# A change to a kernel

A Trainium2 kernel in Tile. Each change is traced through the code before it is run; then its result is given, and at the end why.

## The reference

~~~python
import numpy as np
import jax
import jax.numpy as jnp
def _softmax(x, axis=-1):
    return jax.nn.softmax(x, axis=axis)
def _gelu(x):
    return jax.nn.gelu(x, approximate=True)
def _silu(x):
    return jax.nn.silu(x)
def _sigmoid(x):
    return jax.nn.sigmoid(x)
def _layernorm(x, axis=-1, eps=1e-05):
    m = jnp.mean(x, axis=axis, keepdims=True)
    v = jnp.var(x, axis=axis, keepdims=True)
    return (x - m) / jnp.sqrt(v + eps)
def _scatter_add(tgt, idx, src, axis=0):
    return tgt.at[idx].add(src)
def _segment_sum(src, seg, n):
    return jax.ops.segment_sum(src, seg, n)
kernel_name = 'mk_gnn_preln_d1_gnn_r16_510f3c'
def setup_inputs(seed: int=0):
    np.random.seed(seed)
    _w = jnp.asarray
    def _rec_inputs():
        import jax
        import jax.numpy as jnp
        _gk = jax.random.key(seed)
        x = -0.000202 + 1 * jax.random.normal(jax.random.fold_in(_gk, 1), (6250, 128), jnp.float32)
        _s = jax.random.randint(jax.random.fold_in(_gk, 2), (100000,), 0, 6250, jnp.int32)
        _d = jax.random.randint(jax.random.fold_in(_gk, 3), (100000,), 0, 6250, jnp.int32)
        _loop = jnp.arange(6250, dtype=jnp.int32)
        src = jnp.concatenate([_s, _d, _loop])
        dst = jnp.concatenate([_d, _s, _loop])
        _o = jnp.argsort(dst, stable=True)
        src = src[_o]
        dst = dst[_o]
        return (x, src, dst)
    x, src, dst = _rec_inputs()
    def _L0_gnn_setup():
        import jax, jax.numpy as jnp
        import numpy as np
        N = 3125
        E = 50000
        IN_C, HID_C, OUT_C = (128, 256, 128)
        EPS = 1e-05
        def _lin_params(key, out_f, in_f, bias=True):
            kw, kb = jax.random.split(key)
            bound = 1.0 / np.sqrt(in_f)
            W = jax.random.uniform(kw, (out_f, in_f), jnp.float32, -bound, bound)
            if bias:
                b = jax.random.uniform(kb, (out_f,), jnp.float32, -bound, bound)
                return (W, b)
            return (W, None)
        def _mean_agg(x, src, dst, n):
            msg_sum = jax.ops.segment_sum(x[src], dst, num_segments=n)
            cnt = jax.ops.segment_sum(jnp.ones((src.shape[0], 1), x.dtype), dst, num_segments=n)
            return msg_sum / jnp.maximum(cnt, 1.0)
        def _sage_conv(x, src, dst, Wl, bl, Wr):
            agg = _mean_agg(x, src, dst, x.shape[0])
            out = agg @ Wl.T + bl + x @ Wr.T
            return out
        def _batch_norm(x, gamma, beta):
            mu = jnp.mean(x, axis=0)
            var = jnp.mean(jnp.square(x - mu), axis=0)
            return (x - mu) * jax.lax.rsqrt(var + EPS) * gamma + beta
        key = jax.random.key(seed)
        ks = jax.random.split(key, 12)
        x = jax.random.normal(ks[0], (N, IN_C), jnp.float32)
        edge_index = jax.random.randint(ks[1], (2, E), 0, N, dtype=jnp.int64)
        Wl0, bl0 = _lin_params(ks[2], HID_C, IN_C)
        Wr0, _ = _lin_params(ks[3], HID_C, IN_C, bias=False)
        Wl1, bl1 = _lin_params(ks[4], HID_C, HID_C)
        Wr1, _ = _lin_params(ks[5], HID_C, HID_C, bias=False)
        Wl2, bl2 = _lin_params(ks[6], OUT_C, HID_C)
        Wr2, _ = _lin_params(ks[7], OUT_C, HID_C, bias=False)
        gamma0 = jnp.ones((HID_C,), jnp.float32)
        beta0 = jnp.zeros((HID_C,), jnp.float32)
        gamma1 = jnp.ones((HID_C,), jnp.float32)
        beta1 = jnp.zeros((HID_C,), jnp.float32)
        return {'x': x, 'edge_index': edge_index, 'Wl0': Wl0, 'bl0': bl0, 'Wr0': Wr0, 'gamma0': gamma0, 'beta0': beta0, 'Wl1': Wl1, 'bl1': bl1, 'Wr1': Wr1, 'gamma1': gamma1, 'beta1': beta1, 'Wl2': Wl2, 'bl2': bl2, 'Wr2': Wr2}
    _L0_gnn_all = _L0_gnn_setup()
    _L0_gnn_in = {k: v for k, v in _L0_gnn_all.items() if k in ('Wl0', 'bl0', 'Wr0', 'gamma0', 'beta0', 'Wl1', 'bl1', 'Wr1', 'gamma1', 'beta1', 'Wl2', 'bl2', 'Wr2')}
    del _L0_gnn_all
    return {'x': x, 'src': src, 'dst': dst, 'L0_gnn_Wl0': _L0_gnn_in['Wl0'], 'L0_gnn_bl0': _L0_gnn_in['bl0'], 'L0_gnn_Wr0': _L0_gnn_in['Wr0'], 'L0_gnn_gamma0': _L0_gnn_in['gamma0'], 'L0_gnn_beta0': _L0_gnn_in['beta0'], 'L0_gnn_Wl1': _L0_gnn_in['Wl1'], 'L0_gnn_bl1': _L0_gnn_in['bl1'], 'L0_gnn_Wr1': _L0_gnn_in['Wr1'], 'L0_gnn_gamma1': _L0_gnn_in['gamma1'], 'L0_gnn_beta1': _L0_gnn_in['beta1'], 'L0_gnn_Wl2': _L0_gnn_in['Wl2'], 'L0_gnn_bl2': _L0_gnn_in['bl2'], 'L0_gnn_Wr2': _L0_gnn_in['Wr2']}
def reference(x, src, dst, L0_gnn_Wl0, L0_gnn_bl0, L0_gnn_Wr0, L0_gnn_gamma0, L0_gnn_beta0, L0_gnn_Wl1, L0_gnn_bl1, L0_gnn_Wr1, L0_gnn_gamma1, L0_gnn_beta1, L0_gnn_Wl2, L0_gnn_bl2, L0_gnn_Wr2):
    import jax
    import jax.numpy as jnp
    def _L0_gnn_ref(x, edge_index, Wl0, bl0, Wr0, gamma0, beta0, Wl1, bl1, Wr1, gamma1, beta1, Wl2, bl2, Wr2):
        import jax, jax.numpy as jnp
        import numpy as np
        N = 3125
        E = 50000
        IN_C, HID_C, OUT_C = (128, 256, 128)
        EPS = 1e-05
        def _lin_params(key, out_f, in_f, bias=True):
            kw, kb = jax.random.split(key)
            bound = 1.0 / np.sqrt(in_f)
            W = jax.random.uniform(kw, (out_f, in_f), jnp.float32, -bound, bound)
            if bias:
                b = jax.random.uniform(kb, (out_f,), jnp.float32, -bound, bound)
                return (W, b)
            return (W, None)
        def _mean_agg(x, src, dst, n):
            msg_sum = jax.ops.segment_sum(x[src], dst, num_segments=n)
            cnt = jax.ops.segment_sum(jnp.ones((src.shape[0], 1), x.dtype), dst, num_segments=n)
            return msg_sum / jnp.maximum(cnt, 1.0)
        def _sage_conv(x, src, dst, Wl, bl, Wr):
            agg = _mean_agg(x, src, dst, x.shape[0])
            out = agg @ Wl.T + bl + x @ Wr.T
            return out
        def _batch_norm(x, gamma, beta):
            mu = jnp.mean(x, axis=0)
            var = jnp.mean(jnp.square(x - mu), axis=0)
            return (x - mu) * jax.lax.rsqrt(var + EPS) * gamma + beta
        src, dst = (edge_index[0], edge_index[1])
        h = _sage_conv(x, src, dst, Wl0, bl0, Wr0)
        h = jax.nn.relu(_batch_norm(h, gamma0, beta0))
        h = _sage_conv(h, src, dst, Wl1, bl1, Wr1)
        h = jax.nn.relu(_batch_norm(h, gamma1, beta1))
        h = _sage_conv(h, src, dst, Wl2, bl2, Wr2)
        return jax.nn.log_softmax(h, axis=-1)
    edge_index = jnp.stack([src, dst])
    h = jnp.maximum(_layernorm(x, axis=-1), 0.0)
    x = x + _L0_gnn_ref(h, edge_index, L0_gnn_Wl0, L0_gnn_bl0, L0_gnn_Wr0, L0_gnn_gamma0, L0_gnn_beta0, L0_gnn_Wl1, L0_gnn_bl1, L0_gnn_Wr1, L0_gnn_gamma1, L0_gnn_beta1, L0_gnn_Wl2, L0_gnn_bl2, L0_gnn_Wr2)
    return x
_drawn_inputs = setup_inputs
def setup_inputs(seed=0):
    import zlib
    import numpy as np
    out = dict(_drawn_inputs(seed))
    spreads = {'L0_gnn_gamma0': (1.0, 0.6),
     'L0_gnn_beta0': (0.0, 0.8),
     'L0_gnn_gamma1': (1.0, 0.6),
     'L0_gnn_beta1': (0.0, 0.8)}
    factors = {'L0_gnn_Wl0': 3.239,
     'L0_gnn_bl0': 8.0,
     'L0_gnn_Wl1': 3.851,
     'L0_gnn_bl1': 8.0,
     'L0_gnn_bl2': 8.0}
    for name, (base, spread) in spreads.items():
        noise = np.random.default_rng([zlib.crc32(name.encode()), seed]).standard_normal(out[name].shape)
        drawn = base * np.exp(spread * noise) if base else spread * noise
        out[name] = jnp.asarray(drawn.astype(out[name].dtype))
    for name, factor in factors.items():
        out[name] = (out[name] * factor).astype(out[name].dtype)
    return out
~~~

## The kernel

This version passes the check below. Parts that the changes do not touch are left out, as marked.

~~~python
from contextlib import ExitStack
import concourse.bass as bass
import concourse.tile as tile
from concourse import mybir
from concourse.masks import make_identity
from concourse._compat import with_exitstack
F32 = mybir.dt.float32
I32 = mybir.dt.int32
AF = mybir.ActivationFunctionType
ALU = mybir.AluOpType
AX = mybir.AxisListType
PSUM = bass.MemoryType.PSUM
DRAM = bass.MemoryType.DRAM
P = 128
N = 6250
E = 206250
NB = (N + P - 1) // P
NP = NB * P
TAIL = N - (NB - 1) * P
EP, EC = 125, 1650
CPG = 2
GE = CPG * P
NG = (E + NB * (GE - 1)) // GE
NCH = NG * CPG
EMPTY = 255
LB = 14
EPS = 1e-5
# ... lines 28 to 34 stand in the diff
    src,
    dst,
    wl0,
    wr0,
    wl1,
    wr1,
    w2,
    bl0,
    bl1,
    bl2,
    gamma0,
    beta0,
    gamma1,
    beta1,
    out,
):
    nc = tc.nc
    const = ctx.enter_context(tc.tile_pool(name="const", bufs=1))
    dram = ctx.enter_context(tc.tile_pool(name="dram", bufs=1, space=DRAM))
    ps_tr = ctx.enter_context(tc.tile_pool(name="ps_tr", bufs=2, space=PSUM))
    ps_lin = ctx.enter_context(tc.tile_pool(name="ps_lin", bufs=3, space=PSUM))
    ps_agg = ctx.enter_context(tc.tile_pool(name="ps_agg", bufs=3, space=PSUM))
    slots = dram.tile([P * NCH, 1], I32, name="slots")
    table0 = dram.tile([NP, 128], F32, name="table0")
    table1 = dram.tile([NP, 256], F32, name="table1")
    table2 = dram.tile([NP, 128], F32, name="table2")
    slots_pc = slots.rearrange("(p c) o -> p (c o)", p=P)
    ident = const.tile([P, P], F32, name="ident")
    make_identity(nc, ident)
    ones = const.tile([P, P], F32, name="ones")
    nc.vector.memset(ones, 1.0)
    iota_i = const.tile([P, P], I32, name="iota_i")
    nc.gpsimd.iota(iota_i, pattern=[[1, P]], base=0, channel_multiplier=0)
    iota = const.tile([P, P], F32, name="iota")
    nc.vector.tensor_copy(iota, iota_i)
    part_i = const.tile([P, 1], I32, name="part_i")
    nc.gpsimd.iota(part_i, pattern=[[0, 1]], base=0, channel_multiplier=1)
    part = const.tile([P, 1], F32, name="part")
    nc.vector.tensor_copy(part, part_i)
    before = const.tile([P, P], F32, name="before")
    nc.vector.tensor_scalar(before, iota, part, None, op0=ALU.is_gt)
    idx = const.tile([P, NCH], I32, name="idx")
    words = const.tile([P, NCH], I32, name="words")
    lo = const.tile([P, NCH], F32, name="lo")
    gbin = const.tile([1, NG], I32, name="gbin")
    rcnt = const.tile([P, NB], F32, name="rcnt")
    x_sb = const.tile([P, NB, 128], F32, name="x_sb")
    hT = const.tile([P, 2, NP], F32, name="hT")
    wl0_sb = const.tile([P, 256], F32, name="wl0_sb")
    wr0_sb = const.tile([P, 256], F32, name="wr0_sb")
    wl1_sb = const.tile([P, 2, 256], F32, name="wl1_sb")
    wr1_sb = const.tile([P, 2, 256], F32, name="wr1_sb")
    w2_sb = const.tile([P, 2, 256], F32, name="w2_sb")
    vec = {}
    for name, ap in (("bl0", bl0), ("bl1", bl1), ("gamma0", gamma0), ("beta0", beta0),
                     ("gamma1", gamma1), ("beta1", beta1)):
        vec[name] = const.tile([P, 2], F32, name=f"v_{name}")
    bl2_b = const.tile([P, 128], F32, name="bl2_b")
    def load_rest():
        nc.sync.dma_start(x_sb[:, :NB - 1, :], x[:(NB - 1) * P, :].rearrange("(b p) f -> p b f", p=P))
        nc.vector.memset(x_sb[:, NB - 1, :], 0.0)
        nc.sync.dma_start(x_sb[:TAIL, NB - 1, :], x[(NB - 1) * P:, :])
        nc.scalar.dma_start(wl0_sb, wl0)
        nc.scalar.dma_start(wr0_sb, wr0)
        nc.scalar.dma_start(wl1_sb, wl1.rearrange("(k p) o -> p k o", p=P))
        nc.scalar.dma_start(wr1_sb, wr1.rearrange("(k p) o -> p k o", p=P))
        nc.scalar.dma_start(w2_sb, w2.rearrange("(k p) o -> p k o", p=P))
        for name, ap in (("bl0", bl0), ("bl1", bl1), ("gamma0", gamma0), ("beta0", beta0),
                         ("gamma1", gamma1), ("beta1", beta1)):
            nc.scalar.dma_start(vec[name], ap)
        nc.scalar.dma_start(bl2_b, bl2.to_broadcast([P, 128]))
    with tc.tile_pool(name="edges", bufs=1) as ep, tc.tile_pool(name="edges2", bufs=2) as ep2:
        dst_i = ep.tile([EP, EC], I32, name="dst_i")
        src_i = ep.tile([EP, EC], I32, name="src_i")
        nc.sync.dma_start(dst_i, dst)
        nc.sync.dma_start(src_i, src)
        load_rest()
        nc.gpsimd.memset(words, EMPTY)
        nc.sync.dma_start(slots_pc, words)
        hi_i = ep.tile([EP, EC], I32, name="hi_i")
        hi = ep.tile([EP, EC], F32, name="hi")
        nc.vector.tensor_scalar(hi_i, dst_i, 7, None, op0=ALU.logical_shift_right)
        nc.vector.tensor_copy(hi, hi_i)
        nc.vector.tensor_scalar(dst_i, dst_i, 127, None, op0=ALU.bitwise_and)
        nc.vector.tensor_scalar(src_i, src_i, 8, None, op0=ALU.logical_shift_left)
        nc.vector.tensor_tensor(src_i, src_i, dst_i, op=ALU.bitwise_or)
        cnt = ep.tile([EP, NB], F32, name="cnt")
        for b in range(NB):
            eq = ep2.tile([EP, EC], F32, name="eq")
            nc.vector.tensor_scalar(eq, hi, float(b), None, op0=ALU.is_equal, op1=ALU.add,
                                    accum_out=cnt[:, b:b + 1])
# ... lines 126 to 129 left out
        pl = ps_lin.tile([P, 512], F32, name="lin")
# ... lines 131 to 134 left out
        base = ep.tile([P, NB], F32, name="base")
# ... lines 136 to 157 left out
        nc.vector.scalar_tensor_tensor(slot, slot, float(NCH), hi_i, op0=ALU.mult, op1=ALU.add)
# ... lines 159 to 167 left out
        nc.gpsimd.iota(g_i, pattern=[[1, NG]], base=0, channel_multiplier=0)
# ... lines 169 to 173 left out
    with tc.tile_pool(name="ln", bufs=1) as lp, tc.tile_pool(name="ln3", bufs=3) as lp3:
        stats = lp.tile([P, NB, 6], F32, name="stats")
        mv = lp.tile([P, NB, 2], F32, name="mv")
        rstd = lp.tile([P, NB], F32, name="rstd")
# ... lines 178 to 183 left out
        for b0 in range(0, NB, 4):
# ... lines 185 to 192 left out
            pt = ps_tr.tile([P, 512], F32, name="tr")
# ... lines 194 to 200 left out
    work = ctx.enter_context(tc.tile_pool(name="work", bufs=2))
    ohp = ctx.enter_context(tc.tile_pool(name="ohp", bufs=8))
    def aggregate(table, f, rows, fw, acc, ahead):
        nc.vector.memset(acc, 0.0)
        pend = []
        bins = {}
        def finish(g, oh, r):
            pa = ps_agg.tile([P, 512], F32, name="agg")
            for k in range(CPG):
                nc.tensor.matmul(pa[:, :fw], oh[:, k, :], r[:, k, :fw], start=(k == 0), stop=(k == CPG - 1))
            if g not in bins:
                _, vals = nc.values_load_multi_w_load_instructions(
                    gbin[0:1, g:g + LB], engines=[mybir.EngineType.DVE], min_val=0, max_val=NB - 1,
                    skip_runtime_bounds_check_because="a count of at most NB - 1 comparisons that hold")
                bins.update(zip(range(g, g + LB), vals))
            to = acc[:, bass.ds(bins.pop(g) * fw, fw)]
            nc.vector.tensor_add(to, to, pa[:, :fw])
        for g in range(NG):
            r = rows(g)
            for k in range(CPG):
                c = g * CPG + k
                nc.gpsimd.indirect_dma_start(
                    out=r[:, k, :f], out_offset=None, in_=table,
                    in_offset=bass.IndirectOffsetOnAxis(ap=idx[:, c:c + 1], axis=0))
            oh = ohp.tile([P, CPG, P], F32, name="oh")
            nc.vector.tensor_tensor(
                oh, iota.unsqueeze(1).to_broadcast([P, CPG, P]),
                lo[:, g * CPG:(g + 1) * CPG].unsqueeze(2).to_broadcast([P, CPG, P]), op=ALU.is_equal)
            pend.append((g, oh, r))
            if len(pend) > ahead:
                finish(*pend.pop(0))
        for p in pend:
            finish(*p)
    def linear(aggs, wl, wr, hin, bias, stats):
        nk = len(hin)
        for ci, c0 in enumerate(range(0, NP, CW)):
            w = min(CW, NP - c0)
            aT = work.tile([P, 2, CW], F32, name="aT")
            for k in range(nk):
                pt = ps_tr.tile([P, 512], F32, name="tr")
                for i in range(w // P):
                    nc.tensor.transpose(pt[:, i * P:(i + 1) * P], aggs(c0 // P + i, k), ident)
                nc.scalar.copy(aT[:, k, :w], pt[:, :w])
            got = []
            for o in range(2):
                pl = ps_lin.tile([P, 512], F32, name="lin")
                for k in range(nk):
                    nc.tensor.matmul(pl[:, :w], wl[k][:, o * P:(o + 1) * P], aT[:, k, :w],
                                     start=(k == 0), stop=False)
                for k in range(nk):
                    nc.tensor.matmul(pl[:, :w], wr[k][:, o * P:(o + 1) * P], hT[:, hin[k], c0:c0 + w],
                                     start=False, stop=(k == nk - 1))
                got.append(pl)
            v = min(w, N - c0)
            for o in range(2):
                nc.scalar.activation(hT[:, o, c0:c0 + w], got[o][:, :w], AF.Identity, bias=bias[:, o:o + 1])
                nc.vector.bn_stats(stats[:, o, ci, :], hT[:, o, c0:c0 + v])
    def norm_factors(stats, gamma):
        mv = work.tile([P, 2, 2], F32, name="bmv")
        sc = work.tile([P, 2], F32, name="bsc")
        for o in range(2):
            nc.vector.bn_aggr(mv[:, o, :], stats[:, o].rearrange("p c s -> p (c s)"))
        nc.vector.tensor_scalar(sc, mv[:, :, 1], EPS, None, op0=ALU.add)
        nc.scalar.activation(sc, sc, AF.Sqrt)
        nc.vector.reciprocal(sc, sc)
        nc.vector.tensor_mul(sc, sc, gamma)
        return mv, sc
    def norm(c0, w, mv, sc, beta):
        for o in range(2):
            h = hT[:, o, c0:c0 + w]
            nc.vector.tensor_scalar(h, h, mv[:, o, 0:1], sc[:, o:o + 1], op0=ALU.subtract, op1=ALU.mult)
            nc.scalar.activation(h, h, AF.Relu, bias=beta[:, o:o + 1])
    nchunk = (NP + CW - 1) // CW
    stats0 = const.tile([P, 2, nchunk, 6], F32, name="stats0")
    stats1 = const.tile([P, 2, nchunk, 6], F32, name="stats1")
    with tc.tile_pool(name="l0", bufs=1) as l0:
        acc = l0.tile([P, NB * 129], F32, name="acc0")
        ring = [l0.tile([P, CPG, 129], F32, name=f"ring{i}") for i in range(8)]
        for r in ring:
            nc.vector.memset(r[:, :, 128:129], 1.0)
        aggregate(table0, 128, lambda g: ring[g % len(ring)], 129, acc, 5)
        a3 = acc.rearrange("p (b f) -> p b f", f=129)
        nc.vector.tensor_scalar(rcnt, a3[:, :, 128], 1.0, None, op0=ALU.max)
        nc.vector.reciprocal(rcnt, rcnt)
        nc.vector.tensor_mul(a3[:, :, :128], a3[:, :, :128], rcnt.unsqueeze(2).to_broadcast([P, NB, 128]))
        linear(lambda b, k: a3[:, b, :128], [wl0_sb], [wr0_sb], [1], vec["bl0"], stats0)
    mv, sc = norm_factors(stats0, vec["gamma0"])
    for c0 in range(0, NP, CW):
        w = min(CW, NP - c0)
        norm(c0, w, mv, sc, vec["beta0"])
        st = work.tile([P, CW // P, 256], F32, name="st")
        for i in range(w // P):
            pt = ps_tr.tile([P, 512], F32, name="tr")
            for o in range(2):
                nc.tensor.transpose(pt[:, o * P:(o + 1) * P], hT[:, o, c0 + i * P:c0 + (i + 1) * P], ident)
            nc.scalar.copy(st[:, i, :], pt[:, :256])
        nc.sync.dma_start(table1[c0:c0 + w, :].rearrange("(b p) f -> p b f", p=P), st[:, :w // P, :])
    with tc.tile_pool(name="l1", bufs=1) as l1, tc.tile_pool(name="l1r", bufs=7) as l1r:
        acc = l1.tile([P, NB * 256], F32, name="acc1")
        aggregate(table1, 256, lambda g: l1r.tile([P, CPG, 256], F32, name="rows1"), 256, acc, 5)
        a3 = acc.rearrange("p (b f) -> p b f", f=256)
        nc.vector.tensor_mul(a3, a3, rcnt.unsqueeze(2).to_broadcast([P, NB, 256]))
        linear(lambda b, k: a3[:, b, k * P:(k + 1) * P], [wl1_sb[:, 0], wl1_sb[:, 1]],
               [wr1_sb[:, 0], wr1_sb[:, 1]], [0, 1], vec["bl1"], stats1)
    with tc.tile_pool(name="l2", bufs=1) as l2, tc.tile_pool(name="l2r", bufs=8) as l2r, \
            tc.tile_pool(name="fin", bufs=2) as fin:
        own = l2.tile([P, NB, 128], F32, name="own")
        mv, sc = norm_factors(stats1, vec["gamma1"])
        for c0 in range(0, NP, CW):
            w = min(CW, NP - c0)
            norm(c0, w, mv, sc, vec["beta1"])
            st = work.tile([P, CW // P, 256], F32, name="st")
            for i in range(w // P):
                pl = ps_lin.tile([P, 512], F32, name="lin")
                for k in range(2):
                    nc.tensor.matmul(pl[:, :256], hT[:, k, c0 + i * P:c0 + (i + 1) * P], w2_sb[:, k, :],
                                     start=(k == 0), stop=(k == 1))
                nc.scalar.copy(st[:, i, :128], pl[:, :128])
                nc.vector.tensor_add(own[:, c0 // P + i, :], pl[:, 128:256], bl2_b)
            nc.sync.dma_start(table2[c0:c0 + w, :].rearrange("(b p) f -> p b f", p=P), st[:, :w // P, :128])
        acc = l2.tile([P, NB * 128], F32, name="acc2")
        aggregate(table2, 128, lambda g: l2r.tile([P, CPG, 128], F32, name="rows2"), 128, acc, 5)
        a3 = acc.rearrange("p (b f) -> p b f", f=128)
        nb = 7
        for b0 in range(0, NB, nb):
            s = slice(b0, b0 + nb)
            full = [P, nb, 128]
            v = a3[:, s, :]
            nc.vector.tensor_mul(v, v, rcnt[:, s].unsqueeze(2).to_broadcast(full))
            nc.vector.tensor_add(v, v, own[:, s, :])
            m = fin.tile([P, nb], F32, name="m")
            nc.vector.tensor_reduce(m, v, AX.X, ALU.max)
            nc.vector.tensor_sub(v, v, m.unsqueeze(2).to_broadcast(full))
            e = fin.tile(full, F32, name="e")
            nc.scalar.activation(e, v, AF.Exp)
            l = fin.tile([P, nb], F32, name="l")
            nc.vector.tensor_reduce(l, e, AX.X, ALU.add)
            nc.scalar.activation(l, l, AF.Ln)
            nc.vector.tensor_sub(v, v, l.unsqueeze(2).to_broadcast(full))
            o = fin.tile(full, F32, name="o")
            nc.vector.tensor_add(o, v, x_sb[:, s, :])
            whole = min(nb, NB - 1 - b0)
# ... lines 343 to 348 stand in the diff
    from concourse.bass_utils import run_bass_kernel_spmd
    a = {k.replace("L0_gnn_", ""): np.asarray(v) for k, v in inputs.items()}
    def halves(v):
# ... lines 352 to 359 stand in the diff
        "wr1": a["Wr1"].T,
        "w2": np.concatenate([a["Wl2"].T, a["Wr2"].T], axis=1),
        "bl0": halves(a["bl0"]),
        "bl1": halves(a["bl1"]),
        "bl2": a["bl2"].reshape(1, 128),
        "gamma0": halves(a["gamma0"]),
        "beta0": halves(a["beta0"]),
        "gamma1": halves(a["gamma1"]),
# ... lines 368 to 380 stand in the diff
~~~

## The check

Each version is built for the chip and then run in the instruction-level simulator with its race detector on. The run must end, and the outputs must be finite and agree with the reference within bounds. A version can fail by a data race, a semaphore race, a deadlock, NaN or inf, wrong values, a read of memory that it has not written, or a refusal by the build. The simulator fills memory that was never written with NaN and refuses most reads of bytes that still belong to an earlier tile. Tile gives a tile its slot at its first write; tiles of one tag take their slots in the order in which the code first writes them, while other ready work may be reordered; a deadlock over slots is found when the kernel is built.

## Change 1, to the kernel above

~~~diff
--- before.py
+++ after.py
@@ -28,7 +28,7 @@
 CW = 512
 assert EP * EC == E and NG % LB == 0
 @with_exitstack
-def gnn_kernel(
+def general_kernel(
     ctx: ExitStack,
     tc: tile.TileContext,
     x,
@@ -343,6 +343,450 @@
             nc.sync.dma_start(out[b0 * P:(b0 + whole) * P, :].rearrange("(b p) f -> p b f", p=P), o[:, :whole, :])
             if whole < nb:
                 nc.sync.dma_start(out[(NB - 1) * P:, :], o[:TAIL, whole, :])
+BF16 = mybir.dt.bfloat16
+F32R = mybir.dt.float32r
+HB = 7
+TILES = [(0, 256)] + [(256 + CW * i, CW) for i in range(11)] + [(256 + CW * 11, 384)]
+assert TILES[-1][0] + TILES[-1][1] == NP and NB % HB == 0
+NT = len(TILES)
+NPC = 25
+WS = 128
+WSTEP = 16
+NW = (E - WS) // WSTEP + 1
+SR = 375
+NS = E // SR
+PB = 8
+HI = 2 * NB
+BATCHES = [(0, 1), (1, 2), (3, 4), (7, 6), (13, 6), (19, 6)]
+def load_weights(nc, const, a):
+    w = {}
+    for name, shape in (("wl0", [P, 256]), ("wr0", [P, 256])):
+        w[name] = const.tile(shape, F32, name=f"f_{name}")
+        nc.scalar.dma_start(w[name], a[name])
+    for name in ("wl1", "wr1", "w2"):
+        w[name] = const.tile([P, 2, 256], F32, name=f"f_{name}")
+        nc.scalar.dma_start(w[name], a[name].rearrange("(k p) o -> p k o", p=P))
+    for name in ("bl0", "bl1", "gamma0", "beta0", "gamma1", "beta1"):
+        w[name] = const.tile([P, 2], F32, name=f"f_{name}")
+        nc.scalar.dma_start(w[name], a[name])
+    w["bl2"] = const.tile([P, 128], F32, name="f_bl2")
+    nc.scalar.dma_start(w["bl2"], a["bl2"].to_broadcast([P, 128]))
+    return w
+def interleave(*streams):
+    order = []
+    for k, s in enumerate(streams):
+        order += [((i + 0.5) / len(s), k, f) for i, f in enumerate(s)]
+    for _, _, f in sorted(order, key=lambda o: o[:2]):
+        f()
+@with_exitstack
+def dense_kernel(ctx: ExitStack, tc: tile.TileContext, a, flag):
+    nc = tc.nc
+    x, src, dst, out = a["x"], a["src"], a["dst"], a["out"]
+    const = ctx.enter_context(tc.tile_pool(name="fconst", bufs=1))
+    dram = ctx.enter_context(tc.tile_pool(name="fdram", bufs=1, space=DRAM))
+    misc = ctx.enter_context(tc.tile_pool(name="misc", bufs=2, space=PSUM))
+    io = ctx.enter_context(tc.tile_pool(name="io", bufs=2))
+    packed = dram.tile([E, 1], I32, name="packed")
+    windows = dram.tile([NW + 1, WS], I32, name="windows")
+    h0_d = dram.tile([P, NP], F32, name="h0_d")
+    rc_d = dram.tile([NPC, 256], F32, name="rc_d")
+    adj_d = [dram.tile([P, NB * w], BF16, name=f"adj_d{t}") for t, (_, w) in enumerate(TILES)]
+    raw_d = [[dram.tile([P, 2, w], F32, name=f"raw{n}_d{t}") for t, (_, w) in enumerate(TILES)] for n in range(2)]
+    hn_d = [dram.tile([P, 2, w], F32, name=f"hn_d{t}") for t, (_, w) in enumerate(TILES)]
+    p01 = ExitStack()
+    early = p01.enter_context(tc.tile_pool(name="early", bufs=1))
+    samp_i = early.tile([1, NS], I32, name="samp_i")
+    nc.scalar.dma_start(samp_i, dst.rearrange("(r c) -> c r", c=SR)[0:1, :])
+    ident = const.tile([P, P], F32, name="f_ident")
+    make_identity(nc, ident)
+    ident_b = const.tile([P, P], BF16, name="f_ident_b")
+    nc.vector.tensor_copy(ident_b, ident)
+    ones = const.tile([P, P], F32, name="f_ones")
+    nc.vector.memset(ones, 1.0)
+    d0 = const.tile([P, NPC], F32, name="d0")
+    lo_iota = const.tile([P, 128, 4], BF16, name="lo_iota")
+    col_iota = const.tile([P, NB, 16, 2], BF16, name="col_iota")
+    cnt = const.tile([P, 2, NPC], F32, name="cnt")
+    stats = [const.tile([P, 2, NT, 6], F32, name=f"f_stats{n}") for n in range(2)]
+    key = p01.enter_context(tc.tile_pool(name="key", bufs=1))
+    lo_key = key.tile([P, NPC * P], BF16, name="lo_key")
+    col_key = key.tile([P, NPC * P], BF16, name="col_key")
+    x0p = p01.enter_context(tc.tile_pool(name="x0p", bufs=1))
+    x0 = x0p.tile([P, NB, 3, 128], BF16, name="x0")
+    ohp = p01.enter_context(tc.tile_pool(name="f_ohp", bufs=2))
+    sc = ExitStack()
+    pack = sc.enter_context(tc.tile_pool(name="pack", bufs=1))
+    s2 = sc.enter_context(tc.tile_pool(name="s2", bufs=2))
+    s3 = sc.enter_context(tc.tile_pool(name="s3", bufs=3))
+    dst_i = pack.tile([EP, EC], I32, name="f_dst_i")
+    src_i = pack.tile([EP, EC], I32, name="f_src_i")
+    nc.sync.dma_start(dst_i, dst.rearrange("(p c) -> p c", p=EP))
+    nc.sync.dma_start(src_i, src.rearrange("(p c) -> p c", p=EP))
+    nc.vector.tensor_scalar(dst_i, dst_i, 13, None, op0=ALU.logical_shift_left)
+    nc.vector.tensor_tensor(dst_i, dst_i, src_i, op=ALU.bitwise_or)
+    nc.sync.dma_start(packed.rearrange("(p c) o -> p (c o)", p=EP), dst_i)
+    head = NW // 16
+    pk = packed[0:WS, 0:1]
+    nc.sync.dma_start(
+        windows[:16 * head, :].rearrange("(a b) c -> a b c", a=16),
+        bass.AP(pk.tensor, pk.offset, [[WSTEP * head, 16], [WSTEP, head], [1, WS]]))
+    if NW > 16 * head:
+        nc.scalar.dma_start(
+            windows[16 * head:NW, :], bass.AP(pk.tensor, pk.offset + WSTEP * 16 * head, [[WSTEP, NW - 16 * head], [1, WS]]))
+    nc.scalar.dma_start(windows[NW:, :], bass.AP(pk.tensor, pk.offset + E - WS, [[WS, 1], [1, WS]]))
+    it = pack.tile([P, NB * 32], I32, name="f_it")
+    nc.gpsimd.iota(it[:, :NPC], pattern=[[256, NPC]], base=0, channel_multiplier=2)
+    nc.vector.tensor_copy(d0, it[:, :NPC])
+    it2 = pack.tile([P, NB * 32], I32, name="f_it2")
+    nc.gpsimd.iota(it2[:, :512], pattern=[[1, 128], [0, 4]], base=0, channel_multiplier=0)
+    nc.vector.tensor_copy(lo_iota.rearrange("p a b -> p (a b)"), it2[:, :512])
+    nc.gpsimd.iota(it, pattern=[[1, NB], [0, 16], [NB, 2]], base=0, channel_multiplier=0)
+    nc.vector.tensor_copy(col_iota.rearrange("p a b c -> p (a b c)"), it)
+    samp_f = early.tile([1, NS], F32, name="samp_f")
+    nc.vector.tensor_copy(samp_f, samp_i)
+    samp = early.tile([P, NS], F32, name="samp")
+    half = NS // 2
+    for i in range(2):
+        ps = misc.tile([P, 512], F32, name="m")
+        nc.tensor.matmul(ps[:, :half], ones[0:1, :], samp_f[:, i * half:(i + 1) * half], start=True, stop=True)
+        nc.vector.tensor_copy(samp[:, i * half:(i + 1) * half], ps[:, :half])
+    c1 = early.tile([P, NPC], F32, name="c1")
+    r_i = early.tile([P, NPC], I32, name="r_i")
+    c2 = early.tile([P, NPC], F32, name="c2")
+    row_i = early.tile([P, NPC], I32, name="row_i")
+    dst_rows = dst.rearrange("(r c) -> r c", c=SR)
+    def find(q0, n):
+        s = slice(q0, q0 + n)
+        for q in range(q0, q0 + n):
+            junk = s2.tile([P, NS], F32, name="junk")
+            nc.vector.tensor_scalar(junk, samp, d0[:, q:q + 1], None, op0=ALU.is_lt, op1=ALU.add, accum_out=c1[:, q:q + 1])
+        nc.vector.tensor_scalar(r_i[:, s], c1[:, s], -1.0, 0.0, op0=ALU.add, op1=ALU.max)
+        for q in range(q0, q0 + n):
+            g = s3.tile([P, SR], I32, name="g")
+            nc.gpsimd.indirect_dma_start(out=g, out_offset=None, in_=dst_rows,
+                                         in_offset=bass.IndirectOffsetOnAxis(ap=r_i[:, q:q + 1], axis=0))
+            junk = s2.tile([P, SR], F32, name="junk2")
+            nc.vector.tensor_scalar(junk, g, d0[:, q:q + 1], None, op0=ALU.is_lt, op1=ALU.add, accum_out=c2[:, q:q + 1])
+        nc.vector.scalar_tensor_tensor(row_i[:, s], r_i[:, s], float(SR), c2[:, s], op0=ALU.mult, op1=ALU.add)
+        nc.vector.tensor_scalar(row_i[:, s], row_i[:, s], WSTEP.bit_length() - 1, None, op0=ALU.logical_shift_right)
+        nc.vector.tensor_scalar(row_i[:, s], row_i[:, s], float(NW), None, op0=ALU.min)
+    def keys(q0, n):
+        win = s2.tile([P, n, WS], I32, name="win")
+        for i in range(n):
+            nc.gpsimd.indirect_dma_start(out=win[:, i, :], out_offset=None, in_=windows,
+                                         in_offset=bass.IndirectOffsetOnAxis(ap=row_i[:, q0 + i:q0 + i + 1], axis=0))
+        t_i = s2.tile([P, n, WS], I32, name="t_i")
+        dl = s2.tile([P, n, WS], F32, name="dl")
+        nc.vector.tensor_scalar(t_i, win, 13, None, op0=ALU.logical_shift_right)
+        for i in range(n):
+            q = q0 + i
+            nc.vector.tensor_scalar(dl[:, i, :], t_i[:, i, :], d0[:, q:q + 1], None, op0=ALU.subtract)
+            for k in range(2):
+                junk = s2.tile([P, WS], F32, name="junk3")
+                nc.vector.tensor_scalar(junk, dl[:, i, :], float(k), None, op0=ALU.is_equal, op1=ALU.add,
+                                        accum_out=cnt[:, k, q:q + 1])
+        nc.vector.tensor_scalar(t_i, win, 7, 63, op0=ALU.logical_shift_right, op1=ALU.bitwise_and)
+        nc.vector.tensor_scalar(win, win, 127, None, op0=ALU.bitwise_and)
+        kb = s2.tile([P, n, 2, WS], BF16, name="kb")
+        nc.vector.scalar_tensor_tensor(kb[:, :, 1, :], dl, float(NB), t_i, op0=ALU.mult, op1=ALU.add)
+        nc.scalar.copy(kb[:, :, 0, :], win)
+        for i0 in range(0, n, 4):
+            m = min(4, n - i0)
+            pt = misc.tile([P, 2, 4, P], BF16, name="m")
+            for i in range(m):
+                for k in range(2):
+                    nc.tensor.transpose(pt[:, k, i, :], kb[:, i0 + i, k, :], ident_b)
+            c = (q0 + i0) * P
+            nc.scalar.copy(lo_key[:, c:c + m * P], pt[:, 0, :m, :].rearrange("p a b -> p (a b)"))
+            nc.scalar.copy(col_key[:, c:c + m * P], pt[:, 1, :m, :].rearrange("p a b -> p (a b)"))
+        pt = misc.tile([P, 512], F32, name="m")
+        for k in range(2):
+            nc.tensor.transpose(pt[:n, k * P:(k + 1) * P], cnt[:, k, q0:q0 + n], ident)
+        rc = s2.tile([8, P, 2], F32, name="f_rc")
+        for k in range(2):
+            nc.vector.tensor_scalar(rc[:n, :, k], pt[:n, k * P:(k + 1) * P], 1.0, None, op0=ALU.max)
+        nc.vector.reciprocal(rc[:n], rc[:n])
+        nc.sync.dma_start(rc_d[q0:q0 + n, :].rearrange("q (p k) -> q p k", k=2), rc[:n])
+    find(*BATCHES[0])
+    find(*BATCHES[1])
+    keys(*BATCHES[0])
+    w = load_weights(nc, const, a)
+    GB = 7
+    for b0 in range(0, NB, GB):
+        xt = s2.tile([P, GB, 128], F32, name="xt")
+        whole = min(GB, NB - 1 - b0)
+        nc.sync.dma_start(xt[:, :whole, :], x[b0 * P:(b0 + whole) * P, :].rearrange("(b p) f -> p b f", p=P))
+        if whole < GB:
+            nc.vector.memset(xt[:, whole, :], 0.0)
+            nc.sync.dma_start(xt[:TAIL, whole, :], x[(NB - 1) * P:, :])
+        st = s2.tile([P, GB, 6], F32, name="st")
+        mv = s2.tile([P, GB, 2], F32, name="mv")
+        rstd = s2.tile([P, GB], F32, name="rstd")
+        for i in range(GB):
+            nc.vector.bn_stats(st[:, i, :], xt[:, i, :])
+            nc.vector.bn_aggr(mv[:, i, :], st[:, i, :])
+        nc.vector.tensor_scalar(rstd, mv[:, :, 1], EPS, None, op0=ALU.add)
+        nc.scalar.activation(rstd, rstd, AF.Sqrt)
+        nc.vector.reciprocal(rstd, rstd)
+        for i in range(GB):
+            nc.vector.tensor_scalar(xt[:, i, :], xt[:, i, :], mv[:, i, 0:1], rstd[:, i:i + 1],
+                                    op0=ALU.subtract, op1=ALU.mult)
+        nc.scalar.activation(xt, xt, AF.Relu)
+        for i0 in range(0, GB, 4):
+            m = min(4, GB - i0)
+            pt = misc.tile([P, 512], F32, name="m")
+            for i in range(m):
+                nc.tensor.transpose(pt[:, i * P:(i + 1) * P], xt[:, i0 + i, :], ident)
+            ht = s2.tile([P, 512], F32, name="ht")
+            nc.scalar.copy(ht[:, :m * P], pt[:, :m * P])
+            nc.sync.dma_start(h0_d[:, (b0 + i0) * P:(b0 + i0 + m) * P], ht[:, :m * P])
+        part = [x0[:, b0:b0 + GB, k, :] for k in range(3)]
+        nc.scalar.copy(part[0], xt)
+        nc.vector.tensor_sub(xt, xt, part[0])
+        nc.scalar.copy(part[1], xt)
+        nc.vector.tensor_sub(part[2], xt, part[1])
+    keys(*BATCHES[1])
+    for b in BATCHES[2:]:
+        find(*b)
+        keys(*b)
+    sc.close()
+    ps = ExitStack()
+    build_ps = ps.enter_context(tc.tile_pool(name="build_ps", bufs=2, space=PSUM))
+    agg_ps = ps.enter_context(tc.tile_pool(name="agg_ps", bufs=2, space=PSUM))
+    adj_pools = [ps.enter_context(tc.tile_pool(name=f"adj{i}", bufs=1)) for i in range(2)]
+    l0 = ps.enter_context(tc.tile_pool(name="f_l0", bufs=2))
+    adj = {}
+    def build(t):
+        c0, wd = TILES[t]
+        at = adj[t] = adj_pools[(t + 1) % 2].tile([P, NB, CW], BF16, name="adj")
+        steps = []
+        for g in range(wd // 32):
+            p0 = c0 // 2 + 16 * g
+            oh = {}
+            def one_hots(p0=p0, oh=oh):
+                ck = ohp.tile([P, 16, 2], BF16, name="ck")
+                nc.vector.tensor_copy(ck, col_key[:, p0:p0 + 16].unsqueeze(2).to_broadcast([P, 16, 2]))
+                lo = oh["lo"] = ohp.tile([P, 4, 128, 4], BF16, name="lo_oh")
+                nc.vector.tensor_tensor(
+                    lo, lo_iota.unsqueeze(1).to_broadcast([P, 4, 128, 4]),
+                    lo_key[:, p0:p0 + 16].rearrange("p (g n) -> p g n", n=4).unsqueeze(2).to_broadcast([P, 4, 128, 4]),
+                    op=ALU.is_equal)
+                col = oh["col"] = ohp.tile([P, NB, 32], BF16, name="col_oh")
+                nc.vector.tensor_tensor(
+                    col, col_iota.rearrange("p h a b -> p h (a b)"),
+                    ck.rearrange("p a b -> p (a b)").unsqueeze(1).to_broadcast([P, NB, 32]), op=ALU.is_equal)
+            def products(j, g=g, oh=oh, one_hots=one_hots):
+                if j == 0:
+                    one_hots()
+                pb = build_ps.tile([P, 2, 512], F32, name="pb")
+                for i in range(PB):
+                    n = j * PB + i
+                    k = 2 * (i % 4)
+                    nc.tensor.matmul(
+                        pb[:, i // 4, :NB * 8].rearrange("p (h d) -> p h d", d=8)[:, :, k:k + 2],
+                        oh["lo"][:, n // 4, :, n % 4], oh["col"][:, :, 2 * n:2 * n + 2], start=True, stop=True)
+                d = 32 * g + 16 * j
+                nc.scalar.copy(at[:, :, d:d + 16].rearrange("p h (b d) -> p b h d", b=2),
+                               pb[:, :, :NB * 8].rearrange("p b (h d) -> p b h d", d=8))
+            steps += [lambda j=j, f=products: f(j) for j in range(2)]
+        def store():
+            for h0 in range(0, NB, HB):
+                nc.sync.dma_start(adj_d[t].rearrange("p (h d) -> p h d", d=wd)[:, h0:h0 + HB, :], at[:, h0:h0 + HB, :wd])
+        return steps + [store]
+    def linear(t, agg, wl, wr, hin, bias, n, raw):
+        c0, wd = TILES[t]
+        v = min(wd, N - c0)
+        nk = len(wl)
+        steps = []
+        def half_of(o):
+            pl = misc.tile([P, 512], F32, name="m")
+            for k in range(nk):
+                nc.tensor.matmul(pl[:, :wd], wr[k][:, o * P:(o + 1) * P], hin[k], start=(k == 0), stop=False)
+            for k in range(nk):
+                nc.tensor.matmul(pl[:, :wd], wl[k][:, o * P:(o + 1) * P], agg[k], start=False, stop=(k == nk - 1))
+            nc.scalar.activation(raw[:, o, :wd], pl[:, :wd], AF.Identity, bias=bias[:, o:o + 1])
+            nc.vector.bn_stats(stats[n][:, o, t, :], raw[:, o, :v])
+            if o == 1:
+                nc.sync.dma_start(raw_d[n][t], raw[:, :, :wd])
+        return [lambda o=o: half_of(o) for o in range(2)]
+    def load_rc(t, pool):
+        c0, wd = TILES[t]
+        rc = pool.tile([P, CW], F32, name="rcb")
+        nc.sync.dma_start(rc[:, :wd], rc_d.rearrange("a b -> (a b)")[c0:c0 + wd].partition_broadcast(P))
+        return rc
+    for f in build(0):
+        f()
+    after = []
+    for t in range(NT):
+        c0, wd = TILES[t]
+        at = adj.pop(t)
+        pa = agg_ps.tile([P, 512], F32, name="pa")
+        def dense(h, pa=pa, at=at, wd=wd):
+            for k in range(3):
+                nc.tensor.matmul(pa[:, :wd], x0[:, h, k, :], at[:, h, :wd],
+                                 start=(h == 0 and k == 0), stop=(h == NB - 1 and k == 2))
+        steps = [lambda h=h, f=dense: f(h) for h in range(NB)]
+        for i, f in enumerate(after):
+            steps.insert(8 + 8 * i, f)
+        if t + 1 < NT:
+            interleave(steps, build(t + 1))
+        else:
+            for f in steps:
+                f()
+        rc = load_rc(t, l0)
+        hin = l0.tile([P, CW], F32, name="hin")
+        nc.sync.dma_start(hin[:, :wd], h0_d[:, c0:c0 + wd])
+        ag = l0.tile([P, CW], F32, name="ag")
+        nc.vector.tensor_mul(ag[:, :wd], pa[:, :wd], rc[:, :wd])
+        raw = io.tile([P, 2, CW], F32, name="raw")
+        after = linear(t, [ag[:, :wd]], [w["wl0"]], [w["wr0"]], [hin[:, :wd]], w["bl0"], 0, raw)
+    for f in after:
+        f()
+    ps.close()
+    p01.close()
+    tot = const.tile([P, 1], F32, name="tot")
+    nc.vector.tensor_reduce(tot, cnt.rearrange("p k q -> p (k q)"), AX.X, ALU.add)
+    pt = misc.tile([P, 512], F32, name="m")
+    nc.tensor.matmul(pt[:, :1], ones, tot, start=True, stop=True)
+    nc.vector.tensor_scalar(flag, pt[0:1, 0:1], float(E), None, op0=ALU.is_equal)
+    def norm_factors(n, gamma):
+        mv = const.tile([P, 2, 2], F32, name=f"f_bmv{n}")
+        s = const.tile([P, 2], F32, name=f"f_bsc{n}")
+        for o in range(2):
+            nc.vector.bn_aggr(mv[:, o, :], stats[n][:, o].rearrange("p c s -> p (c s)"))
+        nc.vector.tensor_scalar(s, mv[:, :, 1], EPS, None, op0=ALU.add)
+        nc.scalar.activation(s, s, AF.Sqrt)
+        nc.vector.reciprocal(s, s)
+        nc.vector.tensor_mul(s, s, gamma)
+        return mv, s
+    def normed(t, n, factors, beta, pool):
+        c0, wd = TILES[t]
+        mv, s = factors
+        hn = pool.tile([P, 2, CW], F32, name="hn")
+        nc.scalar.dma_start(hn[:, :, :wd], raw_d[n][t])
+        for o in range(2):
+            nc.vector.tensor_scalar(hn[:, o, :wd], hn[:, o, :wd], mv[:, o, 0:1], s[:, o:o + 1],
+                                    op0=ALU.subtract, op1=ALU.mult)
+            nc.scalar.activation(hn[:, o, :wd], hn[:, o, :wd], AF.Relu, bias=beta[:, o:o + 1])
+        return hn
+    def aggregate(t, table, fw, pools, extra):
+        c0, wd = TILES[t]
+        abf, af, acc = pools
+        nf = fw // P
+        pa = [acc.tile([P, 512], F32, name=f"pa{f}") for f in range(nf)]
+        for ci, h0 in enumerate(range(0, NB, HB)):
+            ab = abf.tile([P, HB * CW], BF16, name="ab")
+            nc.sync.dma_start(ab[:, :HB * wd], adj_d[t][:, h0 * wd:(h0 + HB) * wd])
+            ar = af.tile([P, HB * CW], F32R, name="ar")
+            nc.vector.tensor_copy(ar[:, :HB * wd], ab[:, :HB * wd])
+            for i in range(HB):
+                h = h0 + i
+                for f in range(nf):
+                    for k in range(2):
+                        nc.tensor.matmul(pa[f][:, :wd], table[:, h, k, f * P:(f + 1) * P], ar[:, i * wd:(i + 1) * wd],
+                                         start=(h == 0 and k == 0), stop=(h == NB - 1 and k == 1))
+            if ci < len(extra):
+                extra[ci]()
+        return pa
+    with tc.tile_pool(name="x1p", bufs=1) as x1p, tc.tile_pool(name="abf1", bufs=3) as abf, \
+            tc.tile_pool(name="af1", bufs=2) as af, tc.tile_pool(name="f_l1", bufs=2) as l1, \
+            tc.tile_pool(name="acc1", bufs=2, space=PSUM) as acc:
+        x1 = x1p.tile([P, NB, 2, 256], F32R, name="x1")
+        factors = norm_factors(0, w["gamma0"])
+        for t, (c0, wd) in enumerate(TILES):
+            hn = normed(t, 0, factors, w["beta0"], l1)
+            nc.scalar.dma_start(hn_d[t], hn[:, :, :wd])
+            for i0 in range(0, wd // P, 2):
+                m = min(2, wd // P - i0)
+                b = c0 // P + i0
+                pt = misc.tile([P, 2, 256], F32, name="m")
+                for i in range(m):
+                    for o in range(2):
+                        nc.tensor.transpose(pt[:, i, o * P:(o + 1) * P], hn[:, o, (i0 + i) * P:(i0 + i + 1) * P], ident)
+                nc.scalar.copy(x1[:, b:b + m, 0, :], pt[:, :m, :])
+                nc.vector.tensor_sub(x1[:, b:b + m, 1, :], pt[:, :m, :], x1[:, b:b + m, 0, :])
+        after = []
+        for t, (c0, wd) in enumerate(TILES):
+            pa = aggregate(t, x1, 256, (abf, af, acc), [lambda: None] + after)
+            rc = load_rc(t, l1)
+            hin = l1.tile([P, 2, CW], F32, name="hn")
+            nc.scalar.dma_start(hin[:, :, :wd], hn_d[t])
+            ag = l1.tile([P, 2, CW], F32, name="ag")
+            for f in range(2):
+                nc.vector.tensor_mul(ag[:, f, :wd], pa[f][:, :wd], rc[:, :wd])
+            raw = io.tile([P, 2, CW], F32, name="raw")
+            after = linear(t, [ag[:, f, :wd] for f in range(2)], [w["wl1"][:, k] for k in range(2)],
+                           [w["wr1"][:, k] for k in range(2)], [hin[:, k, :wd] for k in range(2)], w["bl1"], 1, raw)
+        for f in after:
+            f()
+    with tc.tile_pool(name="x2p", bufs=1) as x2p, tc.tile_pool(name="abf2", bufs=4) as abf, \
+            tc.tile_pool(name="af2", bufs=3) as af, tc.tile_pool(name="f_l2", bufs=2) as l2, \
+            tc.tile_pool(name="acc2", bufs=2, space=PSUM) as acc:
+        x2 = x2p.tile([P, NB, 2, 128], F32R, name="x2")
+        own = x2p.tile([P, NB, 128], F32, name="f_own")
+        factors = norm_factors(1, w["gamma1"])
+        for t, (c0, wd) in enumerate(TILES):
+            hn = normed(t, 1, factors, w["beta1"], l2)
+            for i0 in range(0, wd // P, 2):
+                m = min(2, wd // P - i0)
+                b = c0 // P + i0
+                pt = misc.tile([P, 2, 256], F32, name="m")
+                for i in range(m):
+                    for k in range(2):
+                        nc.tensor.matmul(pt[:, i, :], hn[:, k, (i0 + i) * P:(i0 + i + 1) * P], w["w2"][:, k, :],
+                                         start=(k == 0), stop=(k == 1))
+                nc.scalar.copy(x2[:, b:b + m, 0, :], pt[:, :m, :128])
+                nc.vector.tensor_sub(x2[:, b:b + m, 1, :], pt[:, :m, :128], x2[:, b:b + m, 0, :])
+                nc.vector.tensor_add(own[:, b:b + m, :], pt[:, :m, 128:], w["bl2"].unsqueeze(1).to_broadcast([P, m, 128]))
+        def finish(t, ag):
+            c0, wd = TILES[t]
+            nb, b = wd // P, c0 // P
+            full = [P, nb, 128]
+            xt = l2.tile([P, 4, 128], F32, name="xt")
+            whole = min(nb, NB - 1 - b)
+            nc.scalar.dma_start(xt[:, :whole, :], x[b * P:(b + whole) * P, :].rearrange("(b p) f -> p b f", p=P))
+            if whole < nb:
+                nc.vector.memset(xt[:, whole, :], 0.0)
+                nc.scalar.dma_start(xt[:TAIL, whole, :], x[(NB - 1) * P:, :])
+            pt = misc.tile([P, 4, 128], F32, name="m")
+            for i in range(nb):
+                nc.tensor.transpose(pt[:, i, :], ag[:, i * P:(i + 1) * P], ident)
+            v = l2.tile([P, 4, 128], F32, name="v")
+            v = v[:, :nb, :]
+            nc.vector.tensor_add(v, pt[:, :nb, :], own[:, b:b + nb, :])
+            m = l2.tile([P, 4], F32, name="mx")
+            nc.vector.tensor_reduce(m[:, :nb], v, AX.X, ALU.max)
+            nc.vector.tensor_sub(v, v, m[:, :nb].unsqueeze(2).to_broadcast(full))
+            e = l2.tile([P, 4, 128], F32, name="e")
+            nc.scalar.activation(e[:, :nb, :], v, AF.Exp)
+            l = l2.tile([P, 4], F32, name="ls")
+            nc.vector.tensor_reduce(l[:, :nb], e[:, :nb, :], AX.X, ALU.add)
+            nc.scalar.activation(l[:, :nb], l[:, :nb], AF.Ln)
+            nc.vector.tensor_sub(v, v, l[:, :nb].unsqueeze(2).to_broadcast(full))
+            nc.vector.tensor_add(xt[:, :nb, :], v, xt[:, :nb, :])
+            if whole:
+                nc.scalar.dma_start(out[b * P:(b + whole) * P, :].rearrange("(b p) f -> p b f", p=P), xt[:, :whole, :])
+            if whole < nb:
+                nc.scalar.dma_start(out[(NB - 1) * P:, :], xt[:TAIL, whole, :])
+        after = []
+        for t, (c0, wd) in enumerate(TILES):
+            pa = aggregate(t, x2, 128, (abf, af, acc), [lambda: None] + after)
+            rc = load_rc(t, l2)
+            ag = l2.tile([P, CW], F32, name="ag")
+            nc.vector.tensor_mul(ag[:, :wd], pa[0][:, :wd], rc[:, :wd])
+            after = [lambda t=t, ag=ag: finish(t, ag)]
+        for f in after:
+            f()
+@with_exitstack
+def gnn_kernel(ctx: ExitStack, tc: tile.TileContext, a):
+    nc = tc.nc
+    top = ctx.enter_context(tc.tile_pool(name="top", bufs=1))
+    flag = top.tile([1, 1], I32, name="flag")
+    dense_kernel(tc, a, flag)
+    found = nc.values_load(flag, min_val=0, max_val=1, skip_runtime_bounds_check_because="the result of a comparison")
+    with tc.If(found == 0):
+        b = {**a, "src": a["src"].rearrange("(p c) -> p c", p=EP), "dst": a["dst"].rearrange("(p c) -> p c", p=EP)}
+        general_kernel(tc, **b)
 def kernel(**inputs):
     import numpy as np
     import concourse.bacc as bacc
@@ -352,8 +796,8 @@
         return np.ascontiguousarray(v.reshape(2, P).T)
     arrays = {
         "x": a["x"],
-        "src": a["src"].reshape(EP, EC),
-        "dst": a["dst"].reshape(EP, EC),
+        "src": a["src"],
+        "dst": a["dst"],
         "wl0": a["Wl0"].T,
         "wr0": a["Wr0"].T,
         "wl1": a["Wl1"].T,
@@ -368,13 +812,13 @@
         "beta1": halves(a["beta1"]),
     }
     nc = bacc.Bacc("TRN2", target_bir_lowering=False, num_devices=1)
-    ins, args = {}, []
+    ins, args = {}, {}
     for name, v in arrays.items():
         v = np.ascontiguousarray(v)
         ins[f"in_{name}"] = v
-        args.append(nc.dram_tensor(f"in_{name}", v.shape, mybir.dt.from_np(v.dtype), kind="ExternalInput").ap())
-    args.append(nc.dram_tensor("out_h", (N, 128), F32, kind="ExternalOutput").ap())
+        args[name] = nc.dram_tensor(f"in_{name}", v.shape, mybir.dt.from_np(v.dtype), kind="ExternalInput").ap()
+    args["out"] = nc.dram_tensor("out_h", (N, 128), F32, kind="ExternalOutput").ap()
     with tile.TileContext(nc) as tc:
-        gnn_kernel(tc, *args)
+        gnn_kernel(tc, args)
     r = run_bass_kernel_spmd(nc, [ins], core_ids=[0])
     return r.results[0]["out_h"]
~~~

### Trace

1. Hunks, in order.
- Hunk 1 renames the old kernel `general_kernel`.
- Hunk 2 adds `dense_kernel`: DRAM tiles `packed`, `windows`, `adj_d`, `raw_d`; PSUM pools `misc`, `build_ps`, `agg_ps`, `acc1`, `acc2`; bf16 one-hot adjacency; `F32R` tables `x1`, `x2`, `ar`. A new `gnn_kernel` runs the old kernel under `tc.If(found == 0)`.
- Hunk 3 passes `src` and `dst` flat.
- Hunk 4 passes arguments as a dict. No semaphore is written by hand.

2. Constants. `TILES` ends at 256 + 5632 + 384 = 6272 = `NP`. `NW` = 206122 // 16 + 1 = 12883, `head` = 805, so 12880 rows come from the first DMA and 3 from the second. The last element read is 16·12882 + 127 = 206239, below `E`. Row `NW` reads `E - WS` onward. The source repeats elements, the destination does not. `NS` = 550. `BATCHES` cover q = 0 to 24.

3. Sample load. `dst.rearrange("(r c) -> c r", c=SR)[0:1, :]` has a last dimension of step 375 with 550 elements. The Trainium skill, "DMA: Bandwidth & Descriptors", states that such a pattern lowers to one descriptor per element and that the limit is 65,535 per engine; 550 is far below it. Whether the builder accepts the pattern is not printed.

4. SBUF in the first phase, bytes per partition.
- `fconst`: about 16.5 KiB, of which weights 8.7 and `col_iota` 3.1.
- `io`: 8 KiB. `early`: 7 KiB. `key`: 12.5 KiB.
- `x0`: 49·3·128·2 = 37632. `f_ohp`: 2·(64 + 4096 + 3136) = 14592.
- Subtotal: 95 KiB.
- `pack`: 25.1 KiB. `s3`: 4.4 KiB. `s2`: about 23 KiB twice. Total with `sc` open: about 170 KiB.
- After `sc.close()`: two `adj` tiles of 50176 give 98 KiB, `f_l0` adds 12 KiB. Total about 205 KiB.

5. That is within 5 KiB of about 208 KiB, so in bytes, padded to 32:
- `fconst`: 512 + 256 + 512 + 128 + 1024 + 3136 + 224 + 1280 + 2048 + 6144 + 192 + 512 + 32 + 128 = 16128.
- `top` 32, `io` 8192.
- `early`: 3·2208 + 4·128 = 7136.
- `key` 12800, `x0` 37632, `f_ohp` 14592, `adj` 100352, `f_l0` 12288.
- Sum 209152, which leaves about 3,700 bytes. Step 4's figure for `fconst` was slightly high.

6. Layer 1 space. `x1` = 49·2·256·4 = 100352; `abf1` 3·7168 = 21504; `af1` 2·14336 = 28672; `f_l1` 2·(4096 + 2048 + 4096) = 20480; with 16128 + 32 + 8192 the sum is 195360. Layer 2: 50176 + 25088 + 28672 + 43008 + about 28800 + 24352 is about 200100. Both fit.

7. PSUM banks. `misc` tag `m` is at most 2 KiB, also for `[P, 2, 4, P]` bf16: 2 banks. `build_ps` takes 2·2 and `agg_ps` 2, for 8 in all. Later `acc1` holds `pa0` and `pa1` twice, 4 + 2 = 6. The `dense_kernel` pools close before `general_kernel` opens its 8.

8. Search. Partition p, column q handles destinations `d0` = 256q + 2p and the next one. `c1` counts samples below `d0`, `r_i` = max(c1 − 1, 0) lies in 0..549, and `c2` counts within that row. The sum 375·r + c2 is the first edge with dst ≥ `d0`, at most 206250, exact in fp32. Shifted by 4 that gives 12890, and `ALU.min` clamps it to row 12883, which step 2 wrote.

9. Does a window hold both destinations? Outside the clamped row `NW`, whose window ends at `E`, the start slips back by at most 15, leaving 113 slots. The mean for two nodes is 66 with a deviation of about 8, so overflow is close to 6 deviations away. On overflow the `cnt` total falls below `E`, `flag` is 0, and the old kernel rewrites `out`. Double counting does not occur, since each edge matches only its own pair.

10. Keys in bf16. The packed word is below 2^26 and handled by shifts and masks only. A valid `col_key` is dl·49 + hi in 0..97, exact. Can a foreign edge alias? dl ≥ 2 gives at least 98, dl ≤ −1 gives at most −1, and rounding keeps them outside 0..97. `col_iota[h, a, c]` = h + 49c agrees. The bf16 transposes write whole, aligned 128-element runs.

11. `rc_d` row q, column 2p + k is node 256q + 2p + k, so `load_rc` reads flat positions up to 6271 of 6400, all written. Pair index `p0` = `c0 // 2 + 16 * g` peaks at 3135, below 3200.

12. `products`. Matmul i writes columns 8h + k and 8h + k + 1 of bank `i // 4`, each with `start=True, stop=True`. Do later starts destroy earlier columns? The Trainium skill, "PSUM — Partial Sum Buffer", states that a first matmul clears bits, not data, so groups that never accumulate again are safe. Four matmuls fill all 392 columns that the copy reads. Column `32 * g + 16 * j` + 8b + k + c equals 2n + c within the group, the right destination. The strided output is slower only.

13. The same rule for `pt[:, i, :]` in layer 2: group i = 0 finishes both k before group i = 1 starts, in program order on TensorE. `linear` and `pa` each use their own tile.

14. Slots. `adj` for t goes to pool (t + 1) % 2 with one buffer; tile t + 1 reuses the slot of t − 1, whose `dense` and `store` were all written earlier. In layer 0, `ag`, `hin` and `raw` of t are consumed by `after` during t + 1, before those of t + 2 are written. In layer 1 `extra` is one empty call plus two halves, run at ci = 1, 2 of 7 chunks, and `hin` shares tag `hn` with at most two live. No cycle appears.

15. Partial tiles. With wd = 256 or 384 only `[:wd]` of `at` is written, and `dense` and `store` read `[:wd]`. `ab[:, :HB * wd]` matches the `(h d)` layout of `adj_d`. In `finish` for t = 12: b = 46, nb = 3, whole = 2; block 2 is set to zero and then loaded for `TAIL` = 106 rows. Padding nodes have zero adjacency rows and finite features.

16. Batch statistics. `bn_stats` runs on chunks of 256, 512 and `v` = 362 columns, so `bn_aggr` must weight by count. The Trainium skill does not say; the six values per chunk are passed whole, and the point rests on the instruction's semantics.

17. Precision and dtypes. `x0` holds three bf16 parts, about 24 bits, against small integer counts that bf16 holds exactly. `x1` and `x2` hold a rounded part plus `pt − part`, and both are summed. If the `F32R` write does not round, the remainder is 0. Each `tensor_sub` has one PSUM input. ScalarE reads `pt` before VectorE, tied through `x1[..., 0, :]`. `F32R` tiles are written by engines only, never by DMA. Whether the builder takes `F32R` and `I32` outputs from arithmetic ops is not printed.

18. `flag` is written from `pt[0:1, 0:1]` before `nc.values_load`; the total 206250 is exact in fp32. `general_kernel` receives reshaped `src`, `dst` and names matching its parameters.

19. Weighing. No printed line shows a certain fault. The open risks are refusals by the build: the margin of about 3,700 bytes of step 5, the strided sample DMA, the strided matmul output and the `F32R` operands. The riskiest new access is the interleaved PSUM write in `products`, closed by `start=True, stop=True` on every matmul and full cover of the 392 columns. The version is expected to pass, with a build refusal as the next most likely outcome.

Verdict before the run: it passes the check (chance of passing: 62 in 100).

### Result

The version passed the check.

## Why change 1 passed

A near version gave wrong values:

~~~text
output 0 (6250, 128): relative error 1.211e-01 (under 2e-2 is asked for); farthest at (4012, 105): -9.131818771362305 for -1.504931926727295
~~~

From that version to this one:

~~~diff
--- before.py
+++ after.py
@@ -576,7 +576,7 @@
                     col, col_iota.rearrange("p h a b -> p h (a b)"),
                     ck.rearrange("p a b -> p (a b)").unsqueeze(1).to_broadcast([P, NB, 32]), op=ALU.is_equal)
-            def products(j, g=g, oh=oh):
+            def products(j, g=g, oh=oh, one_hots=one_hots):
                 if j == 0:
-                    one_hots(oh=oh)
+                    one_hots()
                 pb = build_ps.tile([P, 2, 512], F32, name="pb")
                 for i in range(PB):
~~~

The fragile place is the deferred closures in `build`. The loop over `g` only collects `steps`; they run later, in `for f in build(0): f()` or in `interleave`, when the loop has ended. The rule comes from the code, by Python scoping: a free name is looked up at call time, a default argument is fixed when the function is defined.

In the near version `products` called `one_hots(oh=oh)` with `one_hots` as a free name. Every group then got the last group's function, whose default `p0=p0` is `c0 // 2 + 16 * (wd // 32 - 1)`. The one-hots came from that group's `col_key` and `lo_key` columns, while `d = 32 * g + 16 * j` still followed the right `g`. So all 32-column groups of a tile but the last received the last group's edges. Everything was written and finite, and `flag` comes from `cnt`, which was unaffected, so `general_kernel` did not take over.

The message fits: row 4012 lies in the tile starting at 256 + 512·7 = 3840, in group 172 // 32 = 5 of 16, not the last. Its value was -9.13 for -1.50.

The line that keeps it right is `def products(j, g=g, oh=oh, one_hots=one_hots):`, which binds each group's own function.

The trace in hindsight. Step 12 checked the destination columns and step 11 the range of `p0`, but no step tested the binding of `one_hots`, the line the near run shows to be decisive; the trace assumed each group used its own `p0`.

Step 5 lists `cnt` as 224 and totals `fconst` at 16128. One item, 1280 for `stats`, is right (2·640), and the sum holds, so the margin of about 3,700 bytes stands against a limit known only as about 208 KiB. Step 11 is false in one number: `p0` peaks at 5888 // 2 + 16·11 = 3120, and 3135 is the last column that `p0:p0 + 16` reads, so the bound of 3200 still holds. Step 4's 16.5 KiB for `fconst` is too high, as step 5 itself notes: 16128 bytes are 15.75 KiB.

Steps 3, 16 and 17 rested on unprinted builder or instruction behaviour. The result settles that the build accepts the space, the strided DMA and the `F32R` operands, and that outputs are within bounds in the simulator. Chip behaviour: not run.

To carry over. Where a kernel collects closures in a Python loop and runs them later, check every name that the loop rebinds and a closure uses, inner functions included, for a default-argument binding to its own trip. A late-bound name emits valid instructions on the last trip's indices.
